# A change to a kernel

A Trainium2 kernel in raw Bass for eight cores. Each change is traced through the code before it is run; then its result is given, and at the end why.

## The inputs

From the reference program:

~~~python
kernel_name = 'mk_seq_preln_d1_jaxref_4096_3ba95e'
def setup_inputs(seed: int = 0):
    np.random.seed(seed)
    _w = jnp.asarray
    def _L0_attn_setup():
        import jax, jax.numpy as jnp
        import numpy as np
        B, S, H = (1, 2048, 4096)
        NH = 32
        Q_LORA, KV_LORA = (1536, 512)
        QK_NOPE, QK_ROPE = (128, 64)
        Q_HEAD = QK_NOPE + QK_ROPE
        V_HEAD = 128
        key = jax.random.key(seed)
        ks = jax.random.split(key, 12)
        def lin(k, out_d, in_d):
            s = 1.0 / np.sqrt(in_d)
            return jax.random.uniform(k, (out_d, in_d), jnp.float32, -s, s)
        return {'hidden_size': jax.random.normal(ks[0], (B, S, H), jnp.float32), 'Wq_c': lin(ks[1], Q_LORA, H), 'bq_c': jnp.zeros((Q_LORA,), jnp.float32), 'Wq_up': lin(ks[2], NH * Q_HEAD, Q_LORA), 'bq_up': jnp.zeros((NH * Q_HEAD,), jnp.float32), 'Wkv_c': lin(ks[3], KV_LORA + QK_ROPE, H), 'bkv_c': jnp.zeros((KV_LORA + QK_ROPE,), jnp.float32), 'Wkv_up': lin(ks[4], NH * (QK_NOPE + V_HEAD), KV_LORA), 'bkv_up': jnp.zeros((NH * (QK_NOPE + V_HEAD),), jnp.float32), 'Wo': lin(ks[5], H, V_HEAD), 'bo': jnp.zeros((H,), jnp.float32)}
    _L0_attn_in = _L0_attn_setup()
    def _L0_ffn_setup():
        import jax, jax.numpy as jnp
        import numpy as np
        B_, S, D_IN, D_OUT = (4, 2048, 4096, 4096)
        N, RANK, ALPHA = (8, 16, 32)
        SCALE = ALPHA / RANK
        key = jax.random.key(seed)
        kx, ka, kb, kw, kbias = jax.random.split(key, 5)
        x = jax.random.normal(kx, (B_, S, D_IN), dtype=jnp.float32)
        lora_A = jax.random.normal(ka, (N, RANK, D_IN), dtype=jnp.float32) * (1.0 / np.sqrt(D_IN))
        lora_B = jax.random.normal(kb, (N, D_OUT, RANK), dtype=jnp.float32) * (1.0 / np.sqrt(RANK))
        W = jax.random.normal(kw, (D_OUT, D_IN), dtype=jnp.float32) * (1.0 / np.sqrt(D_IN))
        bias = jax.random.normal(kbias, (D_OUT,), dtype=jnp.float32) * 0.01
        lora_weights = jnp.full((N,), 1.0 / N, dtype=jnp.float32)
        return {'x': x, 'lora_A': lora_A, 'lora_B': lora_B, 'W': W, 'bias': bias, 'lora_weights': lora_weights}
    _L0_ffn_in = _L0_ffn_setup()
    _d = {
        "L0_attn_hidden_size": _L0_attn_in["hidden_size"],
        "L0_attn_Wq_c": _L0_attn_in["Wq_c"],
        "L0_attn_bq_c": _L0_attn_in["bq_c"],
        "L0_attn_Wq_up": _L0_attn_in["Wq_up"],
        "L0_attn_bq_up": _L0_attn_in["bq_up"],
        "L0_attn_Wkv_c": _L0_attn_in["Wkv_c"],
        "L0_attn_bkv_c": _L0_attn_in["bkv_c"],
        "L0_attn_Wkv_up": _L0_attn_in["Wkv_up"],
        "L0_attn_bkv_up": _L0_attn_in["bkv_up"],
        "L0_attn_Wo": _L0_attn_in["Wo"],
        "L0_attn_bo": _L0_attn_in["bo"],
        "L0_ffn_lora_A": _L0_ffn_in["lora_A"],
        "L0_ffn_lora_B": _L0_ffn_in["lora_B"],
        "L0_ffn_W": _L0_ffn_in["W"],
        "L0_ffn_bias": _L0_ffn_in["bias"],
        "L0_ffn_lora_weights": _L0_ffn_in["lora_weights"],
    }
    _x0 = _d["L0_attn_hidden_size"]
    _d["L0_attn_hidden_size"] = jax.random.normal(jax.random.fold_in(jax.random.key(seed), 1), (1, 8192, 4096), dtype=_x0.dtype)
    del _x0
    return _d
~~~

## The kernel

This version passes the check below. Parts that the changes do not touch are left out, as marked.

~~~python
import math
import numpy as np
import ml_dtypes
import concourse.bass as bass
import concourse.mybir as mybir
from concourse.bass_utils import run_bass_kernel_spmd
from contextlib import ExitStack
F32 = mybir.dt.float32
BF16 = mybir.dt.bfloat16
AF = mybir.ActivationFunctionType
ALU = mybir.AluOpType
AX = mybir.AxisListType
NCORE = 8
S = 8192
D = 4096
TOK = 1024
NPAIR = 16
QL = 1536
QH = 192
NOPE = 128
# ... lines 21 to 33 stand in the diff
    d_wkvc = nc.dram_tensor("wkvc_til", [128, 32 * 576], F32, kind="ExternalInput")
    d_bkvc = nc.dram_tensor("bkvc_t", [128, 5], F32, kind="ExternalInput")
    d_wkK = nc.dram_tensor("wkK_til", [128, NPAIR, 4 * 256], F32, kind="ExternalInput")
    d_bkK = nc.dram_tensor("bkupK_t", [128, 32], F32, kind="ExternalInput")
# ... lines 38 to 42 left out
    d_fb = nc.dram_tensor("ffnb_row", [1, D], F32, kind="ExternalInput")
    d_laT = nc.dram_tensor("loraA_til", [128, 32 * 128], F32, kind="ExternalInput")
    d_lbT = nc.dram_tensor("loraBT", [128, D], F32, kind="ExternalInput")
    d_lw = nc.dram_tensor("lwrep", [128, 1], F32, kind="ExternalInput")
# ... lines 47 to 53 stand in the diff
    with ExitStack() as ctx:
        E = ctx.enter_context
        def sb(name, shape, dt=F32):
            return E(nc.sbuf_tensor(name, shape, dt))
        def sem(name):
            return E(nc.semaphore(name))
# ... lines 60 to 62 left out
        sb_bqc = sb("sb_bqc", [128, 12])
        sb_bqup = sb("sb_bqup", [128, 48])
        sb_bkvc = sb("sb_bkvc", [128, 5])
        sb_bkK = sb("sb_bkK", [128, 32])
        sb_bkV = sb("sb_bkV", [128, 32])
# ... lines 68 to 73 stand in the diff
        st_m2 = sb("st_m2", [128, 2])
        st_var = sb("st_var", [128, 2])
        st_sq = sb("st_sq", [128, 2])
# ... lines 77 to 86 left out
        OS_BASE = AR_N - 1536
        arena = sb("arena", [128, AR_N])
        class Carver:
            def __init__(self, base=0, limit=AR_N):
                self.off = base
                self.limit = limit
            def take(self, nfree, dtype):
                ef32 = nfree if dtype == F32 else (nfree + 1) // 2
                ef32 = (ef32 + 15) & ~15
                assert self.off + ef32 <= self.limit
                ap = arena[:, self.off:self.off + ef32]
                self.off += ef32
                if dtype == BF16:
                    ap = ap.bitcast(BF16)[:, 0:nfree]
                return ap
# ... lines 102 to 119 stand in the diff
        b_P = [[B.take(512, BF16) for _ in range(3)] for _ in range(2)]
        b_qch = B.take(12 * 512, BF16).rearrange("p (c f) -> p c f", c=12)
        b_wqup = B.take(12 * 384, BF16).rearrange("p (c f) -> p c f", c=12)
# ... lines 123 to 129 left out
        C = Carver(0, OS_BASE)
# ... lines 131 to 141 left out
        c_x2 = C.take(D, F32)
        c_xn2 = C.take(D, F32)
        CM = Carver(c_main, OS_BASE)
# ... lines 145 to 156 stand in the diff
        s_wqup = sem("s_wqup")
        s_la = sem("s_la")
# ... lines 159 to 161 left out
        s_cx = sem("s_cx")
        s_x2w = sem("s_x2w")
# ... lines 164 to 169 stand in the diff
        ln_m2 = sem("ln_m2")
        ln_var = sem("ln_var")
        ln_std = sem("ln_std")
        ln_rs = sem("ln_rs")
        ln_xn = sem("ln_xn")
        tr_mm = sem("tr_mm")
        kv_mm = sem("kv_mm")
        qc_mm = sem("qc_mm")
# ... lines 178 to 188 left out
        wf_rd = sem("wf_rd")
        ff_mm = sem("ff_mm")
# ... lines 191 to 198 stand in the diff
        os_zero = sem("os_zero")
        rope_mx = sem("rope_mx")
# ... lines 201 to 216 left out
        bo_ev = sem("bo_ev")
        x2_a = sem("x2_a")
# ... lines 219 to 222 left out
        fo_b = sem("fo_b")
        def last_tr_on_bank(b):
# ... lines 225 to 238 stand in the diff
            e.wait_ge(pv_mm, 4 * NPAIR)
            e.wait_ge(p_exp, NPAIR * 256)
# ... lines 241 to 247 left out
        def sync_prog(y):
            for dst, src in [(sb_id, d_id), (sb_ones, d_ones), (sb_onec, d_onec), (sb_bqc, d_bqc),
# ... lines 250 to 285 stand in the diff
                        y.wait_ge(q_mm, p * 6 + half * 3)
                    y.dma_start(out=b_qch, in_=bass.AP(d_qcF, half * (128 * 12 * 512),
# ... lines 288 to 290 left out
            for tt in range(8):
                if tt > 0:
                    y.wait_ge(x2_b, tt)
                y.dma_start(out=c_x, in_=d_x[tt * 128:(tt + 1) * 128, :]).then_inc(s_cx, 16)
                y.wait_ge(x2_b, tt + 1)
                y.dma_start(out=bass.AP(d_x2, tt * 128 * 512, [[512, 128], [TOK * 512, 8], [1, 512]]),
# ... lines 297 to 303 stand in the diff
                    y.wait_ge(fo_b, (ob - 1) * 8)
                y.dma_start(out=c_x2s[ob % 2], in_=bass.AP(d_x2, ob * TOK * 512,
                                                           [[512, 128], [128 * 512, 8], [1, 512]])).then_inc(s_x2r[ob % 2], 16)
                for tt in range(8):
                    y.wait_ge(fo_b, ob * 8 + tt + 1)
                    y.dma_start(out=bass.AP(d_out, tt * 128 * D + ob * 512, [[D, 128], [1, 512]]),
                                in_=c_outs[tt % 2]).then_inc(s_out[tt % 2], 16)
# ... lines 311 to 327 stand in the diff
                    g.wait_ge(k_mm, p * 32)
                g.dma_start(out=b_wkK, in_=bass.AP(d_wkK, p * (4 * 256), [[NPAIR * 4 * 256, 128], [256, 4], [1, 256]])).then_inc(s_wkK, 16)
                if p > 0:
                    g.wait_ge(v_mm, p * 64)
                g.dma_start(out=b_wkV, in_=bass.AP(d_wkV, p * (4 * 256), [[NPAIR * 4 * 256, 128], [256, 4], [1, 256]])).then_inc(s_wkV, 16)
                if p > 0:
                    g.wait_ge(q_mm, p * 6)
                g.dma_start(out=b_wqup, in_=bass.AP(d_wqup, p * (12 * 384), [[NPAIR * 12 * 384, 128], [384, 12], [1, 384]])).then_inc(s_wqup, 16)
# ... lines 336 to 339 left out
                g.tensor_reduce(sb_qm[:, :], sb_qmax[:, :], AX.C, ALU.max).then_inc(g_max, 1)
                g.tensor_reduce(sb_km[:, :], sb_kmax[:, :], AX.C, ALU.max).then_inc(g_max, 1)
            wait_phase_b(g)
            g.dma_start(out=c_la, in_=d_laT.ap().rearrange("p (c f) -> p c f", c=32)).then_inc(s_la, 16)
# ... lines 344 to 350 stand in the diff
                    g.wait_ge(ff_mm, ob * 8)
                for hf in range(2):
                    if hf == 0 and ob > 0:
                        g.wait_ge(wf_rd, ob)
                    g.dma_start(out=c_wf[hf], in_=bass.AP(d_wfT, ob * (32 * 512) + hf * (16 * 512),
                                                          [[8 * 32 * 512, 128], [512, 16], [1, 512]])).then_inc(s_wf[hf], 16)
        def scalar_prog(s):
            def stats(n, x, xsq, x_sem, x_val):
                r = slice(n % 2, n % 2 + 1)
                s.wait_ge(x_sem, x_val)
                if n >= 2:
                    s.wait_ge(ln_nm, n - 1)
                if n >= 1:
                    s.wait_ge(ln_sqs, n)
                s.activation(xsq, x, AF.Copy, accum_out=st_sum[:, r]).then_inc(ln_sum, 1)
                if n >= 2:
                    s.wait_ge(ln_var, 2 * n - 3)
                s.wait_ge(ln_sum, n + 1)
                s.activation(xsq, x, AF.Square, accum_out=st_sqs[:, r]).then_inc(ln_sqs, 1)
            def root(n):
                r = slice(n % 2, n % 2 + 1)
                s.wait_ge(ln_var, 2 * n + 2)
# ... lines 373 to 391 stand in the diff
                for qb in range(2):
                    for kc in range(64):
# ... lines 394 to 397 left out
                        for h in range(2):
                            s.activation(b_P[h][kc % 3], bank(kc % 2 + 2 * h), AF.Exp,
# ... lines 400 to 406 stand in the diff
                root(n)
                for dc in range(0, 32, 2):
                    s.wait_ge(tr_mm, t * 32 + dc + 1)
                    s.copy(c_xn2F[dc][:, tt * 128:tt * 128 + 128], bank(5 + dc % 3)[:, 0:128]).then_inc(tr_ev[0], 1)
        def vector_prog(v):
# ... lines 412 to 417 stand in the diff
                v.tensor_scalar(st_nm[:, r], st_sum[:, r], scalar1=-1.0 / D, scalar2=None, op0=ALU.mult).then_inc(ln_nm, 1)
                v.wait_ge(ln_nm, n + 1)
                v.tensor_tensor(st_m2[:, r], st_nm[:, r], st_nm[:, r], ALU.mult).then_inc(ln_m2, 1)
                v.wait_ge(ln_sqs, n + 1)
                v.wait_ge(ln_m2, n + 1)
                v.tensor_scalar(st_var[:, r], st_sqs[:, r], scalar1=1.0 / D, scalar2=st_m2[:, r],
                                op0=ALU.mult, op1=ALU.subtract).then_inc(ln_var, 1)
                v.wait_ge(ln_var, 2 * n + 1)
                v.tensor_scalar(st_var[:, r], st_var[:, r], scalar1=EPS, scalar2=None, op0=ALU.add).then_inc(ln_var, 1)
                v.wait_ge(ln_std, n + 1)
                v.reciprocal(st_rs[:, r], st_sq[:, r]).then_inc(ln_rs, 1)
                v.wait_ge(ln_rs, n + 1)
# ... lines 430 to 474 stand in the diff
                    n = n_epi(p, qb, h)
# ... lines 476 to 478 left out
                    v.tensor_copy(b_bcast, bank(1 + 2 * h)).then_inc(rb_cp, 1)
# ... lines 480 to 482 left out
                    v.tensor_tensor(b_otmp, bank(4 + h), b_bcast, ALU.mult).then_inc(o_mul, 1)
                    v.wait_ge(o_mul, n)
                    v.wait_ge(os_zero, 1)
                    v.tensor_tensor(b_osum[:, qb * 512:qb * 512 + 512], b_osum[:, qb * 512:qb * 512 + 512],
                                    b_otmp, ALU.add).then_inc(o_add, 1)
            for p in range(NPAIR):
# ... lines 489 to 535 left out
                for qb in range(2):
# ... lines 537 to 545 left out
                    for h in range(2):
# ... lines 547 to 549 left out
                        v.reciprocal(sb_recip[h][0:1, :], bank(6 + h)[0:1, :]).then_inc(rcp, 1)
# ... lines 551 to 553 left out
            v.tensor_scalar(b_osum, b_osum, scalar1=sb_bvsum[:, :], scalar2=None, op0=ALU.add).then_inc(os_b, 1)
# ... lines 555 to 557 left out
            def bias_rows(i):
                for ob in range(8):
                    v.wait_ge(bo_mm, i * 8 + ob + 1)
# ... lines 561 to 567 stand in the diff
                    v.wait_ge(s_x2w, 16 * tt)
                    v.wait_ge(ln_xn, n)
                v.tensor_tensor(c_x2, ps[:, 0:4096], c_biasbc, ALU.add).then_inc(x2_a, 1)
                v.wait_ge(x2_a, tt + 1)
                v.wait_ge(s_cx, 16 * (tt + 1))
                v.tensor_tensor(c_x2, c_x2, c_x, ALU.add).then_inc(x2_b, 1)
                normalise(n, c_x2, c_xn2, x2_b, tt + 1)
                for dc in range(1, 32, 2):
                    v.wait_ge(tr_mm, t * 32 + dc + 1)
                    v.tensor_copy(c_xn2F[dc][:, tt * 128:tt * 128 + 128], bank(5 + dc % 3)[:, 0:128]).then_inc(tr_ev[1], 1)
            v.wait_ge(x2_b, 8)
            bias_rows(1)
            for tt in range(8):
# ... lines 581 to 583 left out
                v.tensor_copy(c_h, bank(tt % 2)[:, 0:128]).then_inc(la_ev, 1)
                v.wait_ge(ht_mm, tt + 1)
                v.wait_ge(v_coef, 1)
                v.tensor_scalar(c_hT[:, tt * 128:tt * 128 + 128], bank(2 + tt % 2)[:, 0:128],
                                scalar1=sb_coef[:, :], scalar2=None, op0=ALU.mult).then_inc(ht_ev, 1)
            v.wait_ge(bo_ev, 16)
            for ob in range(8):
                for tt in range(8):
# ... lines 592 to 595 left out
                    v.tensor_tensor(c_outs[tt % 2], bank(tt), c_biasbc[:, ob * 512:(ob + 1) * 512], ALU.add).then_inc(fo_a, 1)
                    v.wait_ge(fo_a, i + 1)
# ... lines 598 to 669 stand in the diff
                    if p > 0:
                        t.wait_ge(p_exp, n_exp(p - 1, 1, 62 + j % 2, j // 2))
                elif j < 10:
# ... lines 673 to 696 left out
            def values(p, qb, kc):
# ... lines 698 to 706 left out
                if kc % 2 == 1:
                    if kc == 1 and n > 0:
                        t.wait_ge(rcp, n)
                    for h in range(2):
                        t.wait_ge(p_add, n_add(p, qb, kc // 2, h))
                        mm = t.matmul(bank(6 + h)[0:1, :], sb_onec[:, :], b_Ps[h][(kc // 2) % 2],
# ... lines 713 to 715 left out
            def broadcast_recips(p, qb):
                for h in range(2):
# ... lines 718 to 720 left out
                    t.matmul(bank(1 + 2 * h), sb_ones[:, :], sb_recip[h][0:1, :], start=True, stop=True).then_inc(rb_mm, 1)
            for p in range(NPAIR):
                j = 0
                t.wait_ge(s_wqup, 16 * (p + 1))
                for half in range(2):
                    t.wait_ge(s_qch[half], 16 * (p + 1))
                    for qch in range(3):
                        bk = product_bank(p, j)
                        for ql in range(12):
                            mm = t.matmul(bk, b_wqup[:, ql, qch * 128:qch * 128 + 128], b_qch[:, ql, :],
                                          start=(ql == 0), stop=(ql == 11))
# ... lines 732 to 738 stand in the diff
                        for lat in range(4):
                            mm = t.matmul(bk, b_wkK[:, lat, h * 128:h * 128 + 128],
                                          b_kvn[lat][:, tk * 512:tk * 512 + 512], start=(lat == 0), stop=(lat == 3))
                        mm.then_inc(k_mm, 1)
                        j += 1
                t.wait_ge(s_wkV, 16 * (p + 1))
                for tk in range(64):
                    bk = product_bank(p, j)
                    for lat in range(4):
                        mm = t.matmul(bk[:, 0:256], b_kvn[lat][:, tk * 128:tk * 128 + 128], b_wkV[:, lat, :],
                                      start=(lat == 0), stop=(lat == 3))
                    mm.then_inc(v_mm, 1)
# ... lines 751 to 770 left out
            def bias_rows(i):
                t.wait_ge(s_row, 16 * (i + 1))
                for ob in range(8):
# ... lines 774 to 780 stand in the diff
            t.wait_ge(s_wo, 16)
            for tt in range(8):
                if tt == 0:
                    t.wait_ge(bo_ev, 8)
# ... lines 785 to 801 stand in the diff
                for dc in range(32):
                    mm = t.matmul(bank(tt % 2)[:, 0:128], c_xn2F[dc][:, tt * 128:tt * 128 + 128], c_la[:, dc, :],
                                  start=(dc == 0), stop=(dc == 31))
                mm.then_inc(la_mm, 1)
# ... lines 806 to 808 left out
                t.transpose(bank(2 + tt % 2)[:, 0:128], c_h, sb_id[:, :]).then_inc(ht_mm, 1)
            t.wait_ge(s_lb, 16)
            t.wait_ge(ht_ev, 8)
            t.wait_ge(bo_ev, 16)
            for ob in range(8):
                for hf in range(2):
                    t.wait_ge(s_wf[hf], 16 * (ob + 1))
                    for tt in range(8):
                        if hf == 0 and ob > 0:
                            t.wait_ge(fo_a, (ob - 1) * 8 + tt + 1)
                        for dci in range(16):
                            dc = hf * 16 + dci
                            mm = t.matmul(bank(tt), c_xn2F[dc][:, tt * 128:tt * 128 + 128], c_wf[hf][:, dci, :],
# ... lines 822 to 834 left out
def _stage(inputs):
    g = lambda k: np.asarray(inputs[k], np.float32)
    X = g("L0_attn_hidden_size").reshape(S, D)
    Wq_c = g("L0_attn_Wq_c")
# ... lines 839 to 852 left out
    C = np.ascontiguousarray
    PERM, KPERM, VPERM = [], [], []
    for p in range(NPAIR):
# ... lines 856 to 861 left out
        KPERM += list(range(h1 * 256, h1 * 256 + 128))
# ... lines 863 to 869 stand in the diff
                         .reshape(128, NPAIR, 12 * 384))
    base["bqup_t"] = C(bq_up[PERM].reshape(48, 128).T)
    wkvcT = Wkv_c.T
# ... lines 873 to 891 left out
    base["loraA_til"] = C(laT.reshape(32, 128, 128).transpose(1, 0, 2).reshape(128, 32 * 128))
    base["loraBT"] = C(lora_B.transpose(0, 2, 1).reshape(128, D))
    base["lwrep"] = C(np.repeat(lw, 16)[:, None])
# ... lines 895 to 904 stand in the diff
    in_maps = _stage(inputs)
# ... lines 906 to 909 left out
~~~

## The check

Each version is built for the chip and then run in the instruction-level simulator with its race detector on. The run must end, and the outputs must be finite and agree with the reference within bounds. A version can fail by a data race, a semaphore race, a deadlock, NaN or inf, wrong values, a read of memory that it has not written, or a refusal by the build. The simulator fills memory that was never written with NaN and refuses most reads of bytes that still belong to an earlier tile.

## Change 1, to the kernel above

~~~diff
--- before.py
+++ after.py
@@ -21,13 +21,13 @@
 VH = 128
 ISQ = 1.0 / math.sqrt(QH)
 EPS = 1e-5
-NT = 64
 NTB = 16
-QCI = 21
+FORDER = (4, 0, 1, 2, 3)
 def build_nc():
     nc = bass.Bass("TRN2", target_bir_lowering=False)
-    d_x = nc.dram_tensor("x_rot", [S, D], F32, kind="ExternalInput")
-    d_wqcT = nc.dram_tensor("wqcT", [D, QL], F32, kind="ExternalInput")
+    d_xT = nc.dram_tensor("xT_til", [NTB, 128, 32 * 512], F32, kind="ExternalInput")
+    d_x = nc.dram_tensor("x_own", [TOK, D], F32, kind="ExternalInput")
+    d_wqc = nc.dram_tensor("wqc_til", [4, 128, 32 * 384], F32, kind="ExternalInput")
     d_bqc = nc.dram_tensor("bqc_t", [128, 12], F32, kind="ExternalInput")
     d_wqup = nc.dram_tensor("wqup_til", [128, NPAIR, 12 * 384], F32, kind="ExternalInput")
     d_bqup = nc.dram_tensor("bqup_t", [128, 48], F32, kind="ExternalInput")
@@ -47,7 +47,6 @@
     d_id = nc.dram_tensor("ident", [128, 128], F32, kind="ExternalInput")
     d_ones = nc.dram_tensor("ones_row", [1, 128], F32, kind="ExternalInput")
     d_onec = nc.dram_tensor("onecol_bf", [128, 1], BF16, kind="ExternalInput")
-    d_kvF = nc.dram_tensor("kvF_dram", [576, S], BF16)
     d_qcF = nc.dram_tensor("qcF_dram", [2, 128, 12 * 512], BF16)
     d_x2 = nc.dram_tensor("x2_dram", [8, TOK, 512], F32)
     d_out = nc.dram_tensor("out_c", [TOK, D], F32, kind="ExternalOutput")
@@ -68,6 +67,10 @@
         sb_lw = sb("sb_lw", [128, 1])
         sb_coef = sb("sb_coef", [128, 1])
         sb_bvsum = sb("sb_bvsum", [128, 1])
+        sb_invd = sb("sb_invd", [128, 128])
+        sb_neg1 = sb("sb_neg1", [128, 1], BF16)
+        sb_nws = sb("sb_nws", [128, 5])
+        sb_nwq = sb("sb_nwq", [128, 12])
         st_sum = sb("st_sum", [128, 2])
         st_sqs = sb("st_sqs", [128, 2])
         st_nm = sb("st_nm", [128, 2])
@@ -102,18 +105,22 @@
         ps = E(nc.psum_tensor("ps", [128, 4096], F32))
         def bank(b):
             return ps[:, b * 512:(b + 1) * 512]
-        A = Carver()
-        a_x = [A.take(D, F32) for _ in range(2)]
-        a_xsq = A.take(D, F32)
-        a_xn = [A.take(D, F32) for _ in range(2)]
-        a_xnF = [[A.take(512, BF16) for _ in range(32)] for _ in range(2)]
-        a_wkvc = A.take(32 * 576, BF16).rearrange("p (c f) -> p c f", c=32)
-        a_wqct = [A.take(2 * QL, BF16).rearrange("p (c f) -> p c f", c=2) for _ in range(2)]
-        a_kvst = [A.take(512, BF16) for _ in range(2)]
+        A = Carver(20480)
+        a_w = A.take(32 * 578, BF16).rearrange("p (c f) -> p c f", c=32)
+        a_x = [A.take(8 * 512, BF16).rearrange("p (c f) -> p c f", c=8) for _ in range(8)]
+        a_sq = [A.take(512, F32) for _ in range(2)]
+        a_acc = A.take(512, F32)
+        a_m = [A.take(512, F32) for _ in range(2)]
+        a_rs = [A.take(512, F32) for _ in range(2)]
+        a_t = [A.take(512, F32) for _ in range(2)]
         a_qcst = [A.take(512, BF16) for _ in range(2)]
         B = Carver(0, OS_BASE)
         b_kvn = [B.take(S, BF16) for _ in range(4)]
         b_rope = B.take(S, BF16)
+        assert B.off == 20480
+        def a_wq(buf, dc):
+            o = 2048 + 3072 * buf + (dc % 8) * 384
+            return b_kvn[dc // 8][:, o:o + 384]
         b_K = [B.take(S, BF16) for _ in range(2)]
         b_V = B.take(64 * 256, BF16)
         b_Q = [B.take(TOK, BF16) for _ in range(3)]
@@ -145,12 +152,11 @@
         c_wf = [CM.take(16 * 512, BF16).rearrange("p (c f) -> p c f", c=16) for _ in range(2)]
         c_x2s = [CM.take(8 * 512, F32).rearrange("p (c f) -> p c f", c=8) for _ in range(2)]
         s_const = sem("s_const")
-        s_x = [sem("s_x0"), sem("s_x1")]
+        s_xc = [sem(f"s_xc{i}") for i in range(8)]
         s_wkvc = sem("s_wkvc")
         s_wqc = [sem("s_wqc0"), sem("s_wqc1")]
-        s_kvst = [sem("s_kvst0"), sem("s_kvst1")]
+        s_rdup = sem("s_rdup")
         s_qcst = [sem("s_qcst0"), sem("s_qcst1")]
-        s_kvn = sem("s_kvn")
         s_qch = [sem("s_qch0"), sem("s_qch1")]
         s_wkK = sem("s_wkK")
         s_wkV = sem("s_wkV")
@@ -164,6 +170,24 @@
         s_x2r = [sem("s_x2r0"), sem("s_x2r1")]
         s_wf = [sem("s_wf0"), sem("s_wf1")]
         s_out = [sem("s_out0"), sem("s_out1")]
+        a_set = sem("a_set")
+        w1_set = sem("w1_set")
+        nws_mm = sem("nws_mm")
+        nws_ev = sem("nws_ev")
+        sq_rdy = sem("sq_rdy")
+        sq_add = sem("sq_add")
+        row_cp = sem("row_cp")
+        sb_mm = sem("sb_mm")
+        eq_mm = sem("eq_mm")
+        m_cp = sem("m_cp")
+        nm2 = sem("nm2")
+        var_r = sem("var_r")
+        std_r = sem("std_r")
+        rs_r = sem("rs_r")
+        x_rd = sem("x_rd")
+        ev1 = sem("ev1")
+        ev2 = sem("ev2")
+        ev_fin = sem("ev_fin")
         ln_sum = sem("ln_sum")
         ln_sqs = sem("ln_sqs")
         ln_nm = sem("ln_nm")
@@ -191,8 +215,6 @@
         v_coef = sem("v_coef")
         v_bvsum = sem("v_bvsum")
         tr_ev = [sem("tr_ev_a"), sem("tr_ev_v")]
-        kv_ev = sem("kv_ev")
-        qc_ev = sem("qc_ev")
         q_ev = sem("q_ev")
         k_ev = sem("k_ev")
         v_ev = sem("v_ev")
@@ -225,14 +247,18 @@
             return {5: 30, 6: 31, 7: 29}[b]
         def wait_tr_evicted(e, tile, dc):
             e.wait_ge(tr_ev[dc % 2], tile * 16 + dc // 2 + 1)
+        def ev_kv(tb, k):
+            return (tb * 5 if tb < 2 else 24 + tb * 5) + k + 1
+        def ev_q(j):
+            return 10 + j + 1
+        def xc(tb, c):
+            n = tb * 4 + c
+            return n % 8, 16 * (n // 8 + 1)
         def wait_phase_a(e):
+            e.wait_ge(ev_fin, ev_kv(NTB - 1, 4))
             e.wait_ge(kv_mm, 5 * NTB)
-            e.wait_ge(kv_ev, 5 * NTB)
-            e.wait_ge(tr_ev[0], NT * 16)
-            e.wait_ge(tr_ev[1], NT * 16)
-            e.wait_ge(ln_xn, NT)
+            e.wait_ge(s_rdup, 16 * NTB)
             for i in range(2):
-                e.wait_ge(s_kvst[i], 16 * (48 if i == 0 else 32))
                 e.wait_ge(s_qcst[i], 16 * 12)
         def wait_phase_b(e):
             e.wait_ge(os_bf, 1)
@@ -250,36 +276,20 @@
                              (sb_bqup, d_bqup), (sb_bkvc, d_bkvc), (sb_bkK, d_bkK), (sb_bkV, d_bkV),
                              (sb_lw, d_lw)]:
                 y.dma_start(out=dst[:, :], in_=src.ap()).then_inc(s_const, 16)
-            def load_x(t):
-                y.dma_start(out=a_x[t % 2], in_=d_x[t * 128:(t + 1) * 128, :]).then_inc(s_x[t % 2], 16)
-            def store_kv(tb):
-                for f in range(5):
-                    rows = 128 if f < 4 else 64
-                    y.wait_ge(kv_ev, tb * 5 + f + 1)
-                    y.dma_start(out=bass.AP(d_kvF, f * 128 * S + tb * 512, [[S, rows], [1, 512]]),
-                                in_=a_kvst[f % 2][0:rows, :]).then_inc(s_kvst[f % 2], 16)
-            load_x(0)
-            for tb in range(NTB):
-                for tt in range(4):
-                    t = tb * 4 + tt
-                    if t + 1 < NT:
-                        if t >= 1:
-                            y.wait_ge(ln_xn, t)
-                        load_x(t + 1)
-                if tb >= 1:
-                    store_kv(tb - 1)
-                if tb < 2:
-                    for i in range(12):
-                        y.wait_ge(qc_ev, tb * 12 + i + 1)
-                        y.dma_start(out=bass.AP(d_qcF, tb * (128 * 12 * 512) + i * 512, [[12 * 512, 128], [1, 512]]),
-                                    in_=a_qcst[i % 2]).then_inc(s_qcst[i % 2], 16)
-            store_kv(NTB - 1)
+            def dup_rope(tb):
+                y.wait_ge(ev_fin, ev_kv(tb, 0))
+                cols = slice(tb * 512, tb * 512 + 512)
+                y.dma_start(out=b_rope[64:128, cols], in_=b_rope[0:64, cols]).then_inc(s_rdup, 16)
+            dup_rope(0)
+            dup_rope(1)
+            for j in range(24):
+                pas, tb, fi = j // 6, (j % 6) // 3, j % 3
+                y.wait_ge(ev_fin, ev_q(j))
+                y.dma_start(out=bass.AP(d_qcF, tb * (128 * 12 * 512) + (pas * 3 + fi) * 512, [[12 * 512, 128], [1, 512]]),
+                            in_=a_qcst[j % 2]).then_inc(s_qcst[j % 2], 16)
+            for tb in range(2, NTB):
+                dup_rope(tb)
             wait_phase_a(y)
-            for lat in range(4):
-                y.dma_start(out=b_kvn[lat], in_=bass.AP(d_kvF, lat * 128 * S, [[S, 128], [1, S]])).then_inc(s_kvn, 16)
-            for r in range(2):
-                y.dma_start(out=b_rope[64 * r:64 * r + 64, :],
-                            in_=bass.AP(d_kvF, 512 * S, [[S, 64], [1, S]])).then_inc(s_kvn, 16)
             for p in range(NPAIR):
                 for half in range(2):
                     if p * 6 + half * 3 > 0:
@@ -297,7 +307,7 @@
                             in_=c_x2.rearrange("p (a b) -> p a b", a=8)).then_inc(s_x2w, 16)
             y.wait_ge(bo_mm, 8)
             y.dma_start(out=c_rows[0:1, :], in_=d_fb.ap()).then_inc(s_row, 16)
-            y.wait_ge(tr_mm, (NT + 8) * 32)
+            y.wait_ge(tr_mm, 8 * 32)
             y.wait_ge(s_x2w, 16 * 8)
             for ob in range(8):
                 if ob >= 2:
@@ -311,17 +321,34 @@
             for i in range(2):
                 y.wait_ge(s_out[i], 16 * 32)
         def gpsimd_prog(g):
-            g.dma_start(out=a_wkvc, in_=d_wkvc.ap().rearrange("p (c f) -> p c f", c=32)).then_inc(s_wkvc, 16)
-            n = 0
-            for tb in range(2):
-                for pas in range(2):
-                    base = (tb * 2 + pas) * QCI
-                    for dcg in range(16):
-                        if n >= 2:
-                            g.wait_ge(qc_mm, base + dcg - 1 if dcg >= 2 else base - QCI + (15 if dcg == 0 else QCI))
-                        g.dma_start(out=a_wqct[n % 2], in_=bass.AP(d_wqcT, dcg * 2 * 128 * QL,
-                                                                   [[QL, 128], [128 * QL, 2], [1, QL]])).then_inc(s_wqc[n % 2], 16)
-                        n += 1
+            g.dma_start(out=a_w[:, :, 0:576], in_=d_wkvc.ap().rearrange("p (c f) -> p c f", c=32)).then_inc(s_wkvc, 16)
+            g.memset(a_w[:, :, 576:577], 1.0).then_inc(w1_set, 1)
+            def load_x(n):
+                g.dma_start(out=a_x[n % 8].rearrange("p c f -> p (c f)"),
+                            in_=bass.AP(d_xT, (n // 4) * (128 * 32 * 512) + (n % 4) * 4096, [[32 * 512, 128], [1, 4096]])
+                            ).then_inc(s_xc[n % 8], 16)
+            def load_wq(pas):
+                for l in range(4):
+                    o = 2048 + 3072 * (pas % 2)
+                    g.dma_start(out=b_kvn[l][:, o:o + 3072],
+                                in_=bass.AP(d_wqc, pas * (128 * 32 * 384) + l * 3072, [[32 * 384, 128], [1, 3072]])
+                                ).then_inc(s_wqc[pas % 2], 16)
+            for n in range(8):
+                load_x(n)
+            load_wq(0)
+            load_wq(1)
+            for pas in (2, 3):
+                g.wait_ge(qc_mm, (pas - 1) * 6)
+                load_wq(pas)
+            for n in range(8, 4 * NTB):
+                m = n - 8
+                if m % 4 < 3:
+                    g.wait_ge(x_rd, (m // 4) * 3 + m % 4 + 1)
+                elif m // 4 < 2:
+                    g.wait_ge(qc_mm, 21 + 3 * (m // 4))
+                else:
+                    g.wait_ge(kv_mm, (m // 4 + 1) * 5)
+                load_x(n)
             wait_phase_a(g)
             for p in range(NPAIR):
                 if p > 0:
@@ -344,7 +371,7 @@
             g.dma_start(out=c_lb, in_=d_lbT.ap()).then_inc(s_lb, 16)
             g.dma_start(out=c_woT, in_=d_woT.ap()).then_inc(s_wo, 16)
             g.wait_ge(x2_b, 8)
-            g.wait_ge(tr_mm, (NT + 8) * 32)
+            g.wait_ge(tr_mm, 8 * 32)
             g.wait_ge(s_x2w, 16 * 8)
             for ob in range(8):
                 if ob > 0:
@@ -373,19 +400,71 @@
                 if n >= 2:
                     s.wait_ge(ln_rs, n - 1)
                 s.activation(st_sq[:, r], st_var[:, r], AF.Sqrt).then_inc(ln_std, 1)
-            stats(0, a_x[0], a_xsq, s_x[0], 16)
+            def squares(tb, c):
+                slot, val = xc(tb, c)
+                s.wait_ge(s_xc[slot], val)
+                for d in range(8):
+                    dc = c * 8 + d
+                    if dc >= 2:
+                        s.wait_ge(sq_add, tb * 31 + max(dc - 2, 1))
+                    elif tb > 0:
+                        s.wait_ge(sq_add, (tb - 1) * 31 + 30 + dc)
+                    s.activation(a_sq[dc % 2], a_x[slot][:, d, :], AF.Square).then_inc(sq_rdy, 1)
+            def copy_row(tb):
+                s.wait_ge(kv_mm, tb * 5 + 1)
+                if tb >= 2:
+                    s.wait_ge(ev1, ev_kv(tb - 2, 4) if tb >= 4 else ev_q(23))
+                s.copy(a_m[tb % 2][64:65, :], bank(4)[64:65, :]).then_inc(row_cp, 1)
+            def copy_mean(tb):
+                s.wait_ge(sb_mm, tb + 1)
+                s.copy(a_m[tb % 2], bank(5)).then_inc(m_cp, 1)
+            def root_rs(tb):
+                s.wait_ge(var_r, tb + 1)
+                s.activation(a_rs[tb % 2], a_rs[tb % 2], AF.Sqrt).then_inc(std_r, 1)
+            def finish_kv(tb, k):
+                f = FORDER[k]
+                n = ev_kv(tb, k)
+                s.wait_ge(ev2, n)
+                cols = slice(tb * 512, tb * 512 + 512)
+                if f == 4:
+                    s.activation(b_rope[0:64, cols], a_t[(n - 1) % 2][0:64, :], AF.Identity,
+                                 bias=sb_bkvc[0:64, 4:5]).then_inc(ev_fin, 1)
+                else:
+                    s.activation(b_kvn[f][:, cols], a_t[(n - 1) % 2], AF.Identity,
+                                 bias=sb_bkvc[:, f:f + 1]).then_inc(ev_fin, 1)
+            def finish_q(j):
+                n = ev_q(j)
+                fg = (j // 6) * 3 + j % 3
+                s.wait_ge(ev2, n)
+                if j >= 2:
+                    s.wait_ge(s_qcst[j % 2], 16 * (j // 2))
+                s.activation(a_qcst[j % 2], a_t[(n - 1) % 2], AF.Identity, bias=sb_bqc[:, fg:fg + 1]).then_inc(ev_fin, 1)
+            s.wait_ge(s_const, 16 * 9)
+            for c in range(4):
+                squares(0, c)
             for tb in range(NTB):
-                for tt in range(4):
-                    t = tb * 4 + tt
-                    if t + 1 < NT:
-                        stats(t + 1, a_x[(t + 1) % 2], a_xsq, s_x[(t + 1) % 2], 16 * ((t + 1) // 2 + 1))
-                    root(t)
-                    if tt == 0 and tb >= 2:
-                        s.wait_ge(kv_mm, (tb - 1) * 5)
-                    for dc in range(0, 32, 2):
-                        s.wait_ge(tr_mm, t * 32 + dc + 1)
-                        s.copy(a_xnF[tb % 2][dc][:, tt * 128:tt * 128 + 128],
-                               bank(5 + dc % 3)[:, 0:128]).then_inc(tr_ev[0], 1)
+                ahead = tb != 1 and tb < NTB - 1
+                copy_row(tb)
+                if ahead:
+                    squares(tb + 1, 0)
+                copy_mean(tb)
+                root_rs(tb)
+                if ahead:
+                    squares(tb + 1, 1)
+                finish_kv(tb, 0)
+                finish_kv(tb, 1)
+                if ahead:
+                    squares(tb + 1, 2)
+                finish_kv(tb, 2)
+                finish_kv(tb, 3)
+                if ahead:
+                    squares(tb + 1, 3)
+                finish_kv(tb, 4)
+                if tb == 1:
+                    for j in range(24):
+                        finish_q(j)
+                    for c in range(4):
+                        squares(2, c)
             wait_phase_a(s)
             for p in range(NPAIR):
                 s.wait_ge(negc, p + 1)
@@ -400,7 +479,7 @@
                                          bias=sb_negc_col[:, :]).then_inc(p_exp, 1)
             wait_phase_b(s)
             for tt in range(8):
-                n, t = NT + tt, NT + tt
+                n, t = tt, tt
                 if tt >= 1:
                     s.wait_ge(tr_mm, t * 32)
                 stats(n, c_x2, c_xn2, x2_b, tt + 1)
@@ -412,6 +491,8 @@
             v.wait_ge(s_const, 16 * 9)
             v.tensor_scalar(sb_coef[:, :], sb_lw[:, :], scalar1=2.0, scalar2=None, op0=ALU.mult).then_inc(v_coef, 1)
             v.reduce_sum(sb_bvsum[:, :], sb_bkV[:, :], AX.X).then_inc(v_bvsum, 1)
+            v.memset(sb_invd[:, :], 1.0 / D).then_inc(a_set, 1)
+            v.memset(sb_neg1[:, :], -1.0).then_inc(a_set, 1)
             def normalise(n, x, xn, x_sem, x_val):
                 r = slice(n % 2, n % 2 + 1)
                 v.wait_ge(ln_sum, n + 1)
@@ -430,45 +511,77 @@
                 v.wait_ge(x_sem, x_val)
                 v.tensor_scalar(xn, x, scalar1=st_nm[:, r], scalar2=st_rs[:, r],
                                 op0=ALU.add, op1=ALU.mult).then_inc(ln_xn, 1)
-            def flush_kv(tb):
-                for f in range(5):
-                    rows = 128 if f < 4 else 64
-                    k = f % 2
-                    v.wait_ge(kv_mm, tb * 5 + f + 1)
-                    before = tb * (3 if k == 0 else 2) + f // 2
-                    if before > 0:
-                        v.wait_ge(s_kvst[k], 16 * before)
-                    v.tensor_scalar(a_kvst[k][0:rows, :], bank(f)[0:rows, :], scalar1=sb_bkvc[0:rows, f:f + 1],
-                                    scalar2=None, op0=ALU.add).then_inc(kv_ev, 1)
+            def add_squares(tb, c):
+                for d in range(8):
+                    dc = c * 8 + d
+                    if dc == 0:
+                        continue
+                    v.wait_ge(sq_rdy, tb * 32 + dc + 1)
+                    if dc == 1:
+                        if tb > 0:
+                            v.wait_ge(eq_mm, tb)
+                        v.tensor_tensor(a_acc, a_sq[0], a_sq[1], ALU.add).then_inc(sq_add, 1)
+                    else:
+                        v.wait_ge(sq_add, tb * 31 + dc - 1)
+                        v.tensor_tensor(a_acc, a_acc, a_sq[dc % 2], ALU.add).then_inc(sq_add, 1)
+            def scales(tb):
+                m, rs = a_m[tb % 2], a_rs[tb % 2]
+                v.wait_ge(m_cp, tb + 1)
+                if tb >= 2:
+                    v.wait_ge(ev2, ev_kv(tb - 2, 4) if tb >= 4 else ev_q(23))
+                v.scalar_tensor_tensor(rs, m, -1.0, m, op0=ALU.mult, op1=ALU.mult).then_inc(nm2, 1)
+                v.wait_ge(nm2, tb + 1)
+                v.wait_ge(eq_mm, tb + 1)
+                v.scalar_tensor_tensor(rs, bank(6), EPS, rs, op0=ALU.add, op1=ALU.add).then_inc(var_r, 1)
+                v.wait_ge(std_r, tb + 1)
+                v.reciprocal(rs, rs).then_inc(rs_r, 1)
+            def evict(n, rows, bk, nws, tb):
+                t = a_t[(n - 1) % 2][0:rows, :]
+                if n > 2:
+                    v.wait_ge(ev_fin, n - 2)
+                v.wait_ge(rs_r, tb + 1)
+                v.scalar_tensor_tensor(t, a_m[tb % 2][0:rows, :], nws, bk, op0=ALU.mult, op1=ALU.add).then_inc(ev1, 1)
+                v.wait_ge(ev1, n)
+                v.tensor_tensor(t, t, a_rs[tb % 2][0:rows, :], ALU.mult).then_inc(ev2, 1)
+            def evict_kv(tb, k):
+                f = FORDER[k]
+                rows = 128 if f < 4 else 64
+                v.wait_ge(kv_mm, tb * 5 + k + 1)
+                v.wait_ge(nws_ev, 1)
+                evict(ev_kv(tb, k), rows, bank(f)[0:rows, :], sb_nws[0:rows, f:f + 1], tb)
+            v.wait_ge(nws_mm, 1)
+            v.tensor_copy(sb_nws[:, :], bank(7)[:, 0:5]).then_inc(nws_ev, 1)
+            for c in range(4):
+                add_squares(0, c)
             for tb in range(NTB):
-                for tt in range(4):
-                    t = tb * 4 + tt
-                    if t >= 2:
-                        v.wait_ge(tr_mm, (t - 1) * 32)
-                    normalise(t, a_x[t % 2], a_xn[t % 2], s_x[t % 2], 16 * (t // 2 + 1))
-                    if tt == 0 and tb >= 2:
-                        v.wait_ge(kv_mm, (tb - 1) * 5)
-                    for dc in range(1, 32, 2):
-                        v.wait_ge(tr_mm, t * 32 + dc + 1)
-                        v.tensor_copy(a_xnF[tb % 2][dc][:, tt * 128:tt * 128 + 128],
-                                      bank(5 + dc % 3)[:, 0:128]).then_inc(tr_ev[1], 1)
-                if tb >= 1:
-                    flush_kv(tb - 1)
-                if tb < 2:
-                    for pas in range(2):
-                        base = (tb * 2 + pas) * QCI
-                        for f6 in range(6):
-                            fg = pas * 6 + f6
-                            i = tb * 12 + fg
-                            v.wait_ge(qc_mm, base + 15 + f6 + 1)
-                            if i >= 2:
-                                v.wait_ge(s_qcst[i % 2], 16 * (i // 2))
-                            v.tensor_scalar(a_qcst[i % 2], bank(f6), scalar1=sb_bqc[:, fg:fg + 1], scalar2=None,
-                                            op0=ALU.add).then_inc(qc_ev, 1)
-            flush_kv(NTB - 1)
+                ahead = tb != 1 and tb < NTB - 1
+                if ahead:
+                    add_squares(tb + 1, 0)
+                scales(tb)
+                if ahead:
+                    add_squares(tb + 1, 1)
+                evict_kv(tb, 0)
+                evict_kv(tb, 1)
+                if ahead:
+                    add_squares(tb + 1, 2)
+                evict_kv(tb, 2)
+                evict_kv(tb, 3)
+                if ahead:
+                    add_squares(tb + 1, 3)
+                evict_kv(tb, 4)
+                if tb == 1:
+                    for j in range(24):
+                        fg, qtb = (j // 6) * 3 + j % 3, (j % 6) // 3
+                        if qtb == 0:
+                            v.wait_ge(nws_mm, 2 + fg)
+                            v.tensor_copy(sb_nwq[:, fg:fg + 1], bank(7)[:, 8 + fg:9 + fg]).then_inc(nws_ev, 1)
+                        v.wait_ge(qc_mm, j + 1)
+                        v.wait_ge(nws_ev, 2 + fg)
+                        evict(ev_q(j), 128, bank(j % 4), sb_nwq[:, fg:fg + 1], qtb)
+                    for c in range(4):
+                        add_squares(2, c)
             wait_phase_a(v)
             v.memset(b_osum, 0.0).then_inc(os_zero, 1)
-            v.wait_ge(s_kvn, 16 * 6)
             v.tensor_reduce(sb_stab[:, 5:6], b_rope, AX.X, ALU.max, apply_absolute_value=True).then_inc(rope_mx, 1)
             def epilogue(p, qb):
                 for h in range(2):
@@ -561,7 +674,7 @@
                     v.tensor_copy(c_biasbc[:, ob * 512:(ob + 1) * 512], bank(6 + ob % 2)).then_inc(bo_ev, 1)
             bias_rows(0)
             for tt in range(8):
-                n, t = NT + tt, NT + tt
+                n, t = tt, tt
                 v.wait_ge(op_mm, tt + 1)
                 v.wait_ge(bo_ev, 8)
                 if tt > 0:
@@ -598,72 +711,69 @@
                     v.wait_ge(s_x2r[ob % 2], 16 * (ob // 2 + 1))
                     v.tensor_tensor(c_outs[tt % 2], c_outs[tt % 2], c_x2s[ob % 2][:, tt, :], ALU.add).then_inc(fo_b, 1)
         def tensor_prog(t):
-            def kv_matmuls(tb):
-                if tb == 0:
-                    t.wait_ge(s_wkvc, 16)
-                wait_tr_evicted(t, tb * 4 + 3, 30)
-                wait_tr_evicted(t, tb * 4 + 3, 31)
-                for f in range(5):
-                    rows = 128 if f < 4 else 64
-                    if tb < 2:
-                        t.wait_ge(qc_ev, tb * 12 + 6 + f + 1)
-                    else:
-                        t.wait_ge(kv_ev, (tb - 1) * 5 + f + 1)
-                    for dc in range(32):
-                        mm = t.matmul(bank(f)[0:rows, :], a_wkvc[:, dc, f * 128:f * 128 + rows], a_xnF[tb % 2][dc],
-                                      start=(dc == 0), stop=(dc == 31))
-                        if dc == 31:
-                            mm.then_inc(kv_mm, 1)
-                        yield
-            def transposes(tile, src, kv):
+            def transposes(tile, src):
                 for dc in range(32):
                     b = 5 + dc % 3
                     if dc >= 3:
                         wait_tr_evicted(t, tile, dc - 3)
-                    elif tile in (4, 8) and b == 5:
-                        t.wait_ge(qc_ev, (tile // 4) * 12)
-                    elif tile == NT:
-                        t.wait_ge(bo_ev, 8)
-                        t.wait_ge(x2_a, 1)
-                    elif tile > NT:
-                        t.wait_ge(x2_a, tile - NT + 1)
-                    elif tile > 0:
-                        wait_tr_evicted(t, tile - 1, last_tr_on_bank(b))
+                    else:
+                        t.wait_ge(x2_a, tile + 1)
                     t.transpose(bank(b)[:, 0:128], src[:, dc * 128:dc * 128 + 128], sb_id[:, :]).then_inc(tr_mm, 1)
-                    next(kv, None)
-                    next(kv, None)
+            def kv_block(tb, k):
+                f = FORDER[k]
+                rows = 128 if f < 4 else 65
+                if tb > 0:
+                    t.wait_ge(ev1, ev_q(20 + f) if tb == 2 and f < 4 else ev_kv(tb - 1, k))
+                for dc in range(32):
+                    slot, val = xc(tb, dc // 8)
+                    if k == 0 and dc % 8 == 0:
+                        t.wait_ge(s_xc[slot], val)
+                    mm = t.matmul(bank(f)[0:rows, :], a_w[:, dc, f * 128:f * 128 + rows], a_x[slot][:, dc % 8, :],
+                                  start=(dc == 0), stop=(dc == 31))
+                    if k == 4 and tb >= 2 and dc in (7, 15, 23):
+                        mm.then_inc(x_rd, 1)
+                mm.then_inc(kv_mm, 1)
+            def weight_sums(col, rows, chunks):
+                for dc in range(32):
+                    mm = t.matmul(bank(7)[0:rows, col:col + 1], chunks(dc), sb_neg1[:, :], start=(dc == 0), stop=(dc == 31))
+                return mm
             t.wait_ge(s_const, 16 * 9)
-            kv = iter(())
+            t.wait_ge(a_set, 2)
+            t.wait_ge(s_wkvc, 16)
+            t.wait_ge(w1_set, 1)
+            for f in range(5):
+                rows = 128 if f < 4 else 64
+                mm = weight_sums(f, rows, lambda dc: a_w[:, dc, f * 128:f * 128 + rows])
+            mm.then_inc(nws_mm, 1)
             for tb in range(NTB):
-                for tt in range(4):
-                    tile = tb * 4 + tt
-                    t.wait_ge(ln_xn, tile + 1)
-                    transposes(tile, a_xn[tile % 2], kv)
-                for _ in kv:
-                    pass
-                if tb < 2:
-                    wait_tr_evicted(t, tb * 4 + 3, 30)
-                    wait_tr_evicted(t, tb * 4 + 3, 31)
-                    for pas in range(2):
-                        for dcg in range(16):
-                            n = (tb * 2 + pas) * 16 + dcg
-                            t.wait_ge(s_wqc[n % 2], 16 * (n // 2 + 1))
-                            for di in range(2):
-                                dc = dcg * 2 + di
-                                for f6 in range(6):
-                                    fg = pas * 6 + f6
-                                    if dc == 0:
-                                        if pas == 1:
-                                            t.wait_ge(qc_ev, tb * 12 + f6 + 1)
-                                        elif f6 < 5 and tb == 1:
-                                            t.wait_ge(kv_ev, f6 + 1)
-                                    mm = t.matmul(bank(f6), a_wqct[n % 2][:, di, fg * 128:fg * 128 + 128],
-                                                  a_xnF[tb % 2][dc], start=(dc == 0), stop=(dc == 31))
-                                    if dc == 31 or (di == 1 and f6 == 5):
-                                        mm.then_inc(qc_mm, 1)
-                kv = kv_matmuls(tb)
-            for _ in kv:
-                pass
+                kv_block(tb, 0)
+                kv_block(tb, 1)
+                t.wait_ge(row_cp, tb + 1)
+                if tb > 0:
+                    t.wait_ge(m_cp, tb)
+                t.matmul(bank(5), sb_invd[64:65, :], a_m[tb % 2][64:65, :], start=True, stop=True).then_inc(sb_mm, 1)
+                t.wait_ge(sq_add, (tb + 1) * 31)
+                if tb > 0:
+                    t.wait_ge(var_r, tb)
+                t.matmul(bank(6), sb_invd[:, :], a_acc, start=True, stop=True).then_inc(eq_mm, 1)
+                for k in (2, 3, 4):
+                    kv_block(tb, k)
+                if tb == 1:
+                    for j in range(24):
+                        pas, qtb, fi = j // 6, (j % 6) // 3, j % 3
+                        fg = pas * 3 + fi
+                        if j % 6 == 0:
+                            t.wait_ge(s_wqc[pas % 2], 64 * (pas // 2 + 1))
+                        if qtb == 0:
+                            t.wait_ge(nws_ev, 1 + fg)
+                            weight_sums(8 + fg, 128, lambda dc: a_wq(pas % 2, dc)[:, fi * 128:fi * 128 + 128]).then_inc(nws_mm, 1)
+                        t.wait_ge(ev1, ev_kv(1, j + 1) if j < 4 else ev_q(j - 4))
+                        for dc in range(32):
+                            mm = t.matmul(bank(j % 4), a_wq(pas % 2, dc)[:, fi * 128:fi * 128 + 128],
+                                          a_x[qtb * 4 + dc // 8][:, dc % 8, :], start=(dc == 0), stop=(dc == 31))
+                            if pas == 3 and fi == 2 and dc in (7, 15, 23):
+                                mm.then_inc(x_rd, 1)
+                        mm.then_inc(qc_mm, 1)
             wait_phase_a(t)
             def product_bank(p, j):
                 if j < 4:
@@ -732,7 +842,6 @@
                         mm.then_inc(q_mm, 1)
                         j += 1
                 t.wait_ge(s_wkK, 16 * (p + 1))
-                t.wait_ge(s_kvn, 16 * 6)
                 for h in range(2):
                     for tk in range(16):
                         bk = product_bank(p, j)
@@ -774,7 +883,7 @@
                     if ob >= 2:
                         t.wait_ge(bo_ev, i * 8 + ob - 1)
                     elif i == 1:
-                        wait_tr_evicted(t, NT + 7, last_tr_on_bank(6 + ob))
+                        wait_tr_evicted(t, 7, last_tr_on_bank(6 + ob))
                     t.matmul(bank(6 + ob % 2), sb_ones[:, :], c_rows[0:1, ob * 512:(ob + 1) * 512],
                              start=True, stop=True).then_inc(bo_mm, 1)
             bias_rows(0)
@@ -785,17 +894,17 @@
                 else:
                     t.wait_ge(x2_a, tt)
                     for dc in (29, 30, 31):
-                        wait_tr_evicted(t, NT + tt - 1, dc)
+                        wait_tr_evicted(t, tt - 1, dc)
                 for ob in range(8):
                     mm = t.matmul(bank(ob), b_osbf[:, tt * 128:tt * 128 + 128], c_woT[:, ob * 512:(ob + 1) * 512],
                                   start=True, stop=True)
                 mm.then_inc(op_mm, 1)
-                t.wait_ge(ln_xn, NT + tt + 1)
-                transposes(NT + tt, c_xn2, iter(()))
+                t.wait_ge(ln_xn, tt + 1)
+                transposes(tt, c_xn2)
             bias_rows(1)
             t.wait_ge(s_la, 16)
             for dc in (30, 31):
-                wait_tr_evicted(t, NT + 7, dc)
+                wait_tr_evicted(t, 7, dc)
             for tt in range(8):
                 if tt >= 2:
                     t.wait_ge(la_ev, tt - 1)
@@ -863,7 +972,7 @@
         VPERM += list(range(h0 * 256 + 128, h0 * 256 + 256))
         VPERM += list(range(h1 * 256 + 128, h1 * 256 + 256))
     base = {}
-    base["wqcT"] = C(Wq_c.T)
+    base["wqc_til"] = C(Wq_c.T.reshape(32, 128, 4, 384).transpose(2, 1, 0, 3).reshape(4, 128, 32 * 384))
     base["bqc_t"] = C(bq_c.reshape(12, 128).T)
     wqupT = Wq_up[PERM, :].T
     base["wqup_til"] = C(wqupT.reshape(12, 128, NPAIR, 384).transpose(1, 2, 0, 3)
@@ -895,10 +1004,12 @@
     base["ident"] = np.eye(128, dtype=np.float32)
     base["ones_row"] = np.ones((1, 128), np.float32)
     base["onecol_bf"] = np.ones((128, 1), ml_dtypes.bfloat16)
+    XT = X.reshape(NTB, 512, 32, 128).transpose(0, 3, 2, 1).reshape(NTB, 128, 32 * 512)
     in_maps = []
     for c in range(NCORE):
         m = dict(base)
-        m["x_rot"] = C(np.concatenate([X[TOK * c:], X[:TOK * c]], axis=0))
+        m["xT_til"] = C(np.concatenate([XT[2 * c:], XT[:2 * c]], axis=0))
+        m["x_own"] = C(X[TOK * c:TOK * c + TOK])
         in_maps.append(m)
     return in_maps
 def kernel(**inputs):
~~~

### Trace

1. The diff in order.
 - Constants and inputs: `NT`, `QCI` go; `FORDER`, `xT_til`, `x_own`, `wqc_til` arrive; `kvF_dram` goes.
 - SBUF: `sb_invd`, `sb_neg1`, `sb_nws`, `sb_nwq` are added. Carver A starts at 20480, with new `a_w`, `a_x`, `a_sq`, `a_acc`, `a_m`, `a_rs`, `a_t`. `a_wq` lies inside `b_kvn`.
 - Semaphores: `s_xc`, `s_rdup`, and the chain from `a_set` to `ev_fin`; `kv_ev`, `qc_ev`, `s_kvn`, `s_kvst` go.
 - Sync: rope duplication and qc stores.
 - GpSimd: loads of `a_w`, `a_x`, `a_wq`, and a memset of column 576.
 - Scalar: squares, row and mean copies, root, bias.
 - Vector: square sums, scales, evictions, copies of bank 7.
 - Tensor: raw-x products in banks 0-4, mean in 5, mean square in 6, weight sums in 7.
 - Layer norm 2: indices restart at 0.
 - Host: tilings follow the new inputs.

2. Is the arena large enough? A now ends at 20480 + 9248 + 16384 + 1024 + 512 + 3·1024 + 512 = 51232 words; the old A ended at 50176. `AR_N` is in left-out lines, so the total cannot be formed.

3. Can a load overwrite `a_x` too early? Chunk n uses slot n % 8. For n=8, m=0, and the wait is `x_rd` 1. For blocks 0 and 1 the increments come in pass 3, `fi == 2`, at dc 7, 15 and 23, three per block. For n=11 the wait is `qc_mm` 21, after j=20, the last product of block 0. For n=15 it is 24. For n=63, m=55, block 13, chunk 3, the wait is `kv_mm` 70, block 13's last product. The squares also read these bytes, but tensor waits `sq_add` (tb+1)·31 before the blocks that raise `x_rd`. The slots hold.

4. Do `a_wq` and the latents collide in `b_kvn`? Buffer 0 covers columns 2048-5119 and buffer 1 covers 5120-8191. Blocks 0 to 3 write columns 0-2047. Block 4 begins at 2048, and its finish follows `kv_mm` on the tensor queue after all 24 q products. Pass 2 loads wait for `qc_mm` 6 and pass 3 for 12. Four DMAs give 64 per pass, matching `64 * (pas // 2 + 1)`.

5. Do the squares and their sums deadlock or overwrite? For dc=2, scalar waits for `sq_add` tb·31+1, the add that consumed squares 0 and 1; dc=3 waits for the same; dc=31 waits for 29 adds. The next block's first two wait for adds 30 and 31 of the previous block. Vector's first add of block 1 waits for `eq_mm` 1; tensor reaches that with `row_cp` 1, `sb_mm` and `sq_add` 31, all produced earlier. Scalar then copies the mean after squares(1,0), and vector enters `scales(0)`. The cycle is open. With tb=1 not `ahead`, squares of block 2 follow the q work, and their loads need only `x_rd` or `qc_mm`. At tb=15 nothing is ahead.

6. Eviction numbers: block 0 is 1-5, block 1 is 6-10, q is 11-34, and block 2 starts at 24+10+1=35. `a_t` alternates and waits for `ev_fin` n-2. For j=0, bank 0 waits `ev_kv(1,1)`, where `FORDER[1]` is 0; j=3 waits for bank 3's eviction; j=23 reuses bank 3 after j=19. Block 2 bank f waits for `ev_q(20+f)`, the last q product there. Block 15 gives 99 for k=4 on scalar's in-order chain, +1 from zero-based numbering.
   Correction: 24+75+4+1 = 104, and total evictions are 16·5+24 = 104, so the two agree.

7. Is bank 4 accessed by two engines in one quadrant? Scalar copies partition 64 while vector could evict 0-63. Eviction also waits for `rs_r`, which follows the row copy. For row 64, column 576 of `a_w` is 1.0, ordered by `w1_set`; the matmul takes 65 columns, 512-576. The row holds the sum of x; `sb_invd` then yields the mean and mean square. The signs of `nws` and `-m·m` give (xW - mean·sumW)·rs. `a_m` rewriting for blocks 2 and 3 waits for `ev_q(23)`, so q keeps its scales.

8. New operands: GpSimd DMAs cast F32 to BF16, as the Trainium skill's DMA page allows only on that queue; sync's rope copy keeps BF16. Vector's `scalar_tensor_tensor` instructions have one PSUM tensor input each.

9. Who writes the bytes read from bank 7? Writers: `weight_sums(f, rows, ...)` with `rows = 128 if f < 4 else 64`, output `bank(7)[0:rows, col:col + 1]`. For f=0 to 3 this is partitions 0-127 of columns 0-3. For f=4 it is partitions 0-63 of column 4. The reader is `v.tensor_copy(sb_nws[:, :], bank(7)[:, 0:5])`, partitions 0-127 of columns 0-4. Partitions 64-127 of column 4 are therefore read with no writer.
   Could an earlier instruction have filled them? This is tensor's first use of PSUM; no printed memset covers bank 7; vector waits for `nws_mm` 1, then copies at once. The Trainium skill's PSUM page says `first_mm` clears bits, not data, and a matmul touches only the quadrants that it writes, so a 64-row output leaves quadrants 2 and 3 without data. The simulator holds NaN there.
   Is the value used afterwards? `evict_kv` takes `sb_nws[0:64, 4:5]`, so no result depends on it. The read itself still occurs on every schedule, before any eviction. The q copies read column 8+fg over 128 written partitions and are whole.

10. Remaining waits. Phase A ends with `ev_fin` 104, `kv_mm` 80, `s_rdup` 256 and 12 stores per `s_qcst`; these replace `s_kvn` for `b_kvn` and `b_rope`. In layer norm 2, `tr_mm` starts at 0, `t*32` and 8·32 match, and tile 0's banks wait for `x2_a` 1, behind the `bo_ev` 8 taken before the output product. Whether left-out lines name a removed semaphore is not visible.

11. The synchronisation traced above is consistent; the slot reuse of `a_x` was its riskiest part and is closed by `x_rd`, `qc_mm` and `kv_mm`. The one certain fault is the 64 unwritten PSUM words in step 9, met by the first vector copy of a matmul result. The forecast is a stop at that read of never-written memory. The same event may be named as a NaN on the way, and since the words are never consumed, a lenient simulator would let the version through.

Verdict before the run: it reads memory that it has not written, or goes out of bounds (chance of passing: 27 in 100).

### Result

The version read memory that it had not written, or went out of bounds.

~~~text
RuntimeError: Attempt to read data for psum tensor ps (id: 1) accessed memory that's partially uninitialized
~~~

## Trying a fix

Step 9 found it. The partially uninitialized tensor `ps` is bank 7 column 4, partitions 64-127, read by the copy into `sb_nws`. A repair must read only written partitions; splitting the copy does so, with the thresholds of `nws_ev` raised by one for its extra increment.

~~~diff
--- before.py
+++ after.py
@@ -548,8 +548,9 @@
                 rows = 128 if f < 4 else 64
                 v.wait_ge(kv_mm, tb * 5 + k + 1)
-                v.wait_ge(nws_ev, 1)
+                v.wait_ge(nws_ev, 2)
                 evict(ev_kv(tb, k), rows, bank(f)[0:rows, :], sb_nws[0:rows, f:f + 1], tb)
             v.wait_ge(nws_mm, 1)
-            v.tensor_copy(sb_nws[:, :], bank(7)[:, 0:5]).then_inc(nws_ev, 1)
+            v.tensor_copy(sb_nws[:, 0:4], bank(7)[:, 0:4]).then_inc(nws_ev, 1)
+            v.tensor_copy(sb_nws[0:64, 4:5], bank(7)[0:64, 4:5]).then_inc(nws_ev, 1)
             for c in range(4):
                 add_squares(0, c)
@@ -577,5 +578,5 @@
                             v.tensor_copy(sb_nwq[:, fg:fg + 1], bank(7)[:, 8 + fg:9 + fg]).then_inc(nws_ev, 1)
                         v.wait_ge(qc_mm, j + 1)
-                        v.wait_ge(nws_ev, 2 + fg)
+                        v.wait_ge(nws_ev, 3 + fg)
                         evict(ev_q(j), 128, bank(j % 4), sb_nwq[:, fg:fg + 1], qtb)
                     for c in range(4):
@@ -766,5 +767,5 @@
                             t.wait_ge(s_wqc[pas % 2], 64 * (pas // 2 + 1))
                         if qtb == 0:
-                            t.wait_ge(nws_ev, 1 + fg)
+                            t.wait_ge(nws_ev, 2 + fg)
                             weight_sums(8 + fg, 128, lambda dc: a_wq(pas % 2, dc)[:, fi * 128:fi * 128 + 128]).then_inc(nws_mm, 1)
                         t.wait_ge(ev1, ev_kv(1, j + 1) if j < 4 else ev_q(j - 4))
~~~

Both copies now read exactly the partitions that `weight_sums` writes, and evictions use only the copied parts. Column `fg` of `sb_nwq` raises `nws_ev` to 3 + fg; tensor needs 2 + fg before writing its sum, so the counts close without a cycle. The stop came early, so a later race or wrong value may still be hidden, though the traced slot reuse and numbering hold. Chance of passing: 77 in 100.

The patched version passed the check.

The run confirms that the split copy and the raised `nws_ev` counts clear the refused read and that the check finds no second fault behind it; the patched version was not run on a chip. The patch cures the fault: the 64 words without a writer are no longer read. It gives up no part of the change and adds one Vector copy, which the first eviction and the first q weight sum also wait for.

## Why change 1 failed

The deciding rule is the checker's, shown by the message: a read of PSUM that was never written is refused, whether or not the value is used later.

Before the change, the printed evictions kept to the rows that their products wrote: `flush_kv` read `bank(f)[0:rows, :]` with the `rows` of its matmul.

A chip would copy stale words into `sb_nws[64:128, 4:5]`. In the printed code only `sb_nws[0:rows, f:f + 1]` with `rows` 64 uses that column, so no result would change.

The trace in hindsight. Step 9 decided it, by comparing the rows written with the rows copied.

Step 3 recounts correctly. False in step 8: "Vector's `scalar_tensor_tensor` instructions have one PSUM tensor input each"; the one that forms `-m·m` in `scales` reads `m` twice from SBUF and has none, so the true statement is at most one, and its conclusion stands. False in step 6: "Block 15 gives 99 for k=4"; `ev_kv(15, 4)` is 24 + 75 + 4 + 1 = 104, which the step itself corrects.

Step 2 formed no arena total, since `AR_N` is left out; the patched version keeps the same carving, and its pass settles that it fits. That pass also settles, for the simulator, the open doubt of step 10 about removed semaphores in left-out lines.

To carry over. When matmul outputs of differing row counts share a PSUM bank and one copy evacuates them together, check that every partition of every column copied has a writer, even where later code never uses the extra words.
